# A change to a kernel

A Trainium2 kernel in raw Bass. Each change is traced through the code before it is run; then its result is given, and at the end why.

## The inputs

From the reference program:

~~~python
kernel_name = 'mk_conv_preact_d4_conv_nchw256_r4_36ddb8'
~~~

The reference program's inputs, by name, type and shape:

~~~text
x: float32 [32, 64, 56, 56]
L0_conv_W1: float32 [64, 64, 3, 3]
L0_conv_b1: float32 [64]
L0_conv_g1: float32 [64]
L0_conv_bb1: float32 [64]
L0_conv_W2: float32 [64, 64, 3, 3]
L0_conv_b2: float32 [64]
L0_conv_g2: float32 [64]
L0_conv_bb2: float32 [64]
L1_conv_bn1_g: float32 [64]
L1_conv_bn1_b: float32 [64]
L1_conv_bn1_m: float32 [64]
L1_conv_bn1_v: float32 [64]
L1_conv_conv1_w: float32 [64, 64, 3, 3]
L1_conv_bn2_g: float32 [64]
L1_conv_bn2_b: float32 [64]
L1_conv_bn2_m: float32 [64]
L1_conv_bn2_v: float32 [64]
L1_conv_conv2_w: float32 [64, 64, 3, 3]
L1_conv_threshold: float32 [1]
L2_conv_w1: float32 [32, 32, 3, 3]
L2_conv_w2: float32 [32, 32, 3, 3]
L2_conv_g1: float32 [32]
L2_conv_b1: float32 [32]
L2_conv_g2: float32 [64]
L2_conv_b2: float32 [64]
L2_conv_g3: float32 [32]
L2_conv_b3: float32 [32]
L3_conv_offset_w: float32 [18, 64, 3, 3]
L3_conv_deform_w: float32 [64, 64, 3, 3]
~~~

## The kernel

This version passes the check below. Parts that the changes do not touch are left out, as marked.

~~~python
from contextlib import ExitStack
import numpy as np
import concourse.bass as bass
from concourse import mybir
F32 = mybir.dt.float32
BF16 = mybir.dt.bfloat16
U32 = mybir.dt.uint32
ALU = mybir.AluOpType
ACT = mybir.ActivationFunctionType
AX_X = mybir.AxisListType.X
B, C, H, W = 32, 64, 56, 56
P = 128
HW = H * W
PAIRS = B // 2
ROWS = 8
CH = ROWS * W
NCH = H // ROWS
PW = W + 2
PADDED = (H + 2) * PW
TAPS = 9
# ... lines 21 to 26 left out
MAX_NORM = float(np.float32(1.0 - 1e-5))
ATANH_MAX = float(np.arctanh(np.float64(MAX_NORM)))
TY, TX = H + 2, W + 3
ENTRY = 2 * C
IMAGE_ENTRIES = TY * TX
TABLE_IMAGES = 4
PX_TILES = 2 * HW // P
# ... lines 34 to 39 stand in the diff
          'L2_conv_g1', 'L2_conv_b1', 'L2_conv_g2', 'L2_conv_b2', 'L2_conv_g3', 'L2_conv_b3']
def need(eng, sem, value):
    if not (isinstance(value, int) and value <= 0):
        eng.wait_ge(sem, value)
def pause(eng, sem, value, passed):
    if not (isinstance(value, int) and value <= 0):
        eng.wait_ge(sem, value)
        eng.sem_inc(passed, 1)
class Chain:
    def __init__(self, eng, sem, turn, steps):
        self.eng, self.sem, self.base, self.n, self.steps = eng, sem, turn * steps, 0, steps
    def then(self, ins):
        ins.then_inc(self.sem, 1)
        self.n += 1
        self.eng.wait_ge(self.sem, self.base + self.n)
    def end(self):
        assert self.n == self.steps, (self.n, self.steps)
SC = 196
RC = 2 * SC
NR = HW // RC
ROUNDS = NR // 2
# ... lines 61 to 64 left out
SCH = CH // 2
NS = HW // SCH
SUMS = 2 * NS
PART_ROWS = 64 + SUMS
def make_parts(dve, sem, turn, factor, whole, rest, middle, parts, ready):
    c = Chain(dve, sem, turn, 5)
# ... lines 71 to 77 left out
def make_quad_parts(dve, sem, turn, factor, whole, high, rest, middle, masks, parts, ready):
    c = Chain(dve, sem, turn, 4)
# ... lines 80 to 87 left out
def quad_sums(pe, ps, bank, at, select, source, k):
    for q in range(QUADS):
        c = quad_slice(q, k)
        mm = pe.matmul(ps[32 * q:32 * q + 32, bank, at:at + SC], select[:, k, :], source[:, c * SC:(c + 1) * SC],
                       start=(k == 0), stop=(k == ROUNDS - 1))
    return mm
def quad_spread(pe, ps, bank, ones, parts, d):
    for h in range(2):
        mm = pe.matmul(ps[:, bank, h * SC:(h + 1) * SC], ones[:, 2 * d + h, :], parts[:, :], start=True, stop=True)
# ... lines 97 to 105 left out
def chunk(j):
    return slice(j * CH, (j + 1) * CH)
def channel_sums(pe, out, select, source):
    for j in range(NS):
        mm = pe.matmul(out, select[:, j, :], source[:, j * SCH:(j + 1) * SCH], start=(j == 0), stop=(j == NS - 1))
    return mm
def spread_chunk(pe, out, ones, parts, j):
    for h in range(2):
        mm = pe.matmul(out[:, h * SCH:(h + 1) * SCH], ones[:, 2 * j + h, :], parts[:, :], start=True, stop=True)
    return mm
def inner(pad):
    return pad.rearrange("p (y x) -> p y x", x=PW)[:, 1:H + 1, 1:W + 1]
def inner_rows(pad, j):
    return pad.rearrange("p (y x) -> p y x", x=PW)[:, 1 + ROWS * j:1 + ROWS * (j + 1), 1:W + 1]
def window(pad, j, tap):
    dy, dx = divmod(tap, 3)
    return pad.rearrange("p (y x) -> p y x", x=PW)[:, ROWS * j + dy:ROWS * (j + 1) + dy, dx:dx + W]
# ... lines 123 to 127 left out
def rows_of(ap):
    return ap.rearrange("p (y x) -> p y x", x=W)
# ... lines 130 to 138 left out
    def sb(self, name, shape, dtype=F32):
        return self.stack.enter_context(self.nc.sbuf_tensor(self.prefix + name, shape, dtype))
    def ps(self, name, shape, dtype=F32):
        return self.stack.enter_context(self.nc.psum_tensor(self.prefix + name, shape, dtype))
    def sem(self, name):
        self.sems.append(self.nc.alloc_semaphore(self.prefix + name))
        return self.sems[-1]
def setup_phase(nc, io, k):
    with ExitStack() as stack:
# ... lines 148 to 156 left out
        spread = s.sb("spread", [PART_ROWS, NS * P])
        quad_ones = s.sb("quad_ones", [P, SLICES * P])
        max_one = s.sb("max_one", [1, 1])
        ps = s.ps("ps", [P, 8, 512])
# ... lines 161 to 168 left out
        with nc.Block() as block:
# ... lines 170 to 204 left out
            def _(dve):
# ... lines 206 to 255 left out
                for n, q in enumerate((k.q1, k.q2)):
# ... lines 257 to 261 left out
                    for b in range(2):
                        rows = slice(b * C, (b + 1) * C)
# ... lines 264 to 266 left out
                for whole, parts, taps in zip(full, (k.s1, k.s2), (TAPS, PAIR_TAPS)):
                    c.then(dve.tensor_copy(parts[0][:, :], whole[:, :]))
                    left = rest[:, 0:taps * P]
# ... lines 270 to 278 left out
def l0_conv_phase(nc, k, first):
    weights = k.w01 if first else k.w02
# ... lines 281 to 283 left out
    with ExitStack() as stack:
# ... lines 285 to 290 left out
        u = s.sb("u", [P, 2, HW])
        usq = s.sb("usq", [P, HW])
        vout = s.sb("vout", [P, HW])
        fa = s.sb("fa", [P, 8, SC])
        fb = s.sb("fb", [P, 5, SC])
        parts_a, parts_b, high, middle = (s.sb(n, [P, SC], BF16) for n in ("parts_a", "parts_b", "high", "middle"))
        st = s.sb("st", [P, 6 * NCH])
# ... lines 298 to 304 stand in the diff
        small = ps[:, SUM_A, SMALL_AT:SMALL_AT + 3]
        x_in, zeroed, x_stat, g_sum, g_ready, sd_ready = (
            s.sem(n) for n in ("x_in", "zeroed", "x_stat", "g_sum", "g_ready", "sd_ready"))
        tile_ready, sq_ready, sq2_ready, sums_a, gn_step = (
            s.sem(n) for n in ("tile_ready", "sq_ready", "sq2_ready", "sums_a", "gn_step"))
        fa_v, fa_a, factor_a, spread_a, v_written = (
            s.sem(n) for n in ("fa_v", "fa_a", "factor_a", "spread_a", "v_written"))
        conv_done, u_ready, sums_b, fb_v, fb_a, factor_b, spread_b, out_ready, stats, stored = (
            s.sem(n) for n in ("conv_done", "u_ready", "sums_b", "fb_v", "fb_a", "factor_b", "spread_b",
                               "out_ready", "stats", "stored"))
        end_v, end_a, end_pe, last_factor = (s.sem(n) for n in ("end_v", "end_a", "end_pe", "last_factor"))
        blank, filled, passed = (s.sem(n) for n in ("blank", "filled", "passed"))
        parts_a_step, parts_b_step = s.sem("parts_a_step"), s.sem("parts_b_step")
# ... lines 318 to 327 left out
        with nc.Block() as block:
            @block.sync
            def _(sp):
                def load(row):
                    sp.dma_start(xt[:, :], source[bass.ds(row, P), :]).then_inc(x_in, 16)
                def store(row):
                    halves = result[bass.ds(row, P), :].rearrange("(i c) (h n) -> h c i n", c=C, h=2)
                    for h in range(2):
                        sp.dma_start(halves[h], vout[h * C:(h + 1) * C, :].rearrange("c (i n) -> c i n", i=2)
                                     ).then_inc(stored, 16)
# ... lines 338 to 340 left out
                with sp.Fori(0, PAIRS - 2) as i:
                    src = sp.snap(i * P + 2 * P)
                    dst = sp.snap(i * P)
                    sp.wait_ge(sq_ready, i + 2)
                    load(src)
                    sp.wait_ge(out_ready, i * NR + NR)
                    store(dst)
                for i in (PAIRS - 2, PAIRS - 1):
                    sp.wait_ge(out_ready, (i + 1) * NR)
                    store(i * P)
                sp.wait_ge(stored, 32 * PAIRS)
            @block.gpsimd
            def _(pool):
                for t in vpads:
                    pool.memset(t[:, :], 0.0).then_inc(zeroed, 1)
# ... lines 356 to 366 stand in the diff
                            pool.wait_ge(tile_ready, i + 2)
                            need(pool, sums_a, i + 1)
                            pool.tensor_tensor(square2[:, :], tile[:, :], tile[:, :], ALU.mult).then_inc(sq2_ready, 1)
                    pipeline(pool, step)
            @block.scalar
            def _(act):
                scale = gm[:, 6:7] if first else k.bn1[:, 0:1]
                shift = gm[:, 7:8] if first else k.bn1[:, 1:2]
                def deviation(n):
                    act.wait_ge(g_ready, 2 * n + 1)
                    act.activation(gm[:, 5:6], gm[:, 4:5], ACT.Sqrt, bias=k.eps[:, :]).then_inc(sd_ready, 1)
                def normalise(n):
# ... lines 379 to 383 left out
                    act.activation(tile[:, :], xt[:, :], ACT.Identity if first else ACT.Relu,
                                   bias=shift, scale=scale).then_inc(tile_ready, 1)
                    need(act, sums_a, n)
                    act.activation(square[:, :], xt[:, :], ACT.Square, bias=shift, scale=scale).then_inc(sq_ready, 1)
# ... lines 388 to 400 left out
                def evacuate(i, parity, r):
# ... lines 402 to 405 left out
                    for img in range(2):
                        cols = row_chunk(ROUNDS * img + r)
                        bank = ps[:, CONV[2 * (r % 2) + img], 0:RC]
                        act.activation(u[:, parity, cols], bank, ACT.Identity, bias=conv_bias)
                        act.activation(usq[:, cols], bank, ACT.Square, bias=conv_bias).then_inc(u_ready, 1)
# ... lines 411 to 413 left out
                def step(i, parity, has):
# ... lines 415 to 431 left out
                act.activation(gm[:, 5:6], gm[:, 4:5], ACT.Sqrt, bias=k.eps[:, :]).then_inc(end_a, 1)
            @block.tensor
            def _(pe):
# ... lines 435 to 441 left out
                def sum_front(n):
                    pe.wait_ge(sq_ready, n + 1)
                    need(pe, factor_a, n)
                    for r in range(ROUNDS):
                        mm = quad_sums(pe, ps, SUM_A, 0, sel, square, r)
                    if not first:
                        pe.wait_ge(sq2_ready, n + 1)
                        for r in range(ROUNDS):
                            mm = quad_sums(pe, ps, SUM_A, SUM_A2_AT, sel, square2, r)
                    mm.then_inc(sums_a, 1)
                def convolve(i, parity, r, between):
# ... lines 453 to 455 left out
                    for tap in range(TAPS):
                        for half in range(2):
                            for img in range(2):
                                mm = pe.matmul(ps[half * C:(half + 1) * C, CONV[2 * (r % 2) + img], 0:RC],
# ... lines 460 to 674 left out
def mixed_phase(nc, k):
    with ExitStack() as stack:
# ... lines 677 to 694 left out
        ps = s.ps("ps", [P, 8, 512])
        CONV, SUM, SPREAD, SMALL = (0, 1), (2, 3, 7), (4, 5), 6
        CONV2 = CONV + SUM + CONV
        N = NCH
# ... lines 699 to 1162 left out
def sign_conv_phase(nc, k):
    with ExitStack() as stack:
# ... lines 1165 to 1171 left out
        gm = s.sb("gm", [P, 8])
        ps = s.ps("ps", [P, 8, 512])
        N, SMALL = NCH, 6
# ... lines 1175 to 1195 left out
        with nc.Block() as block:
# ... lines 1197 to 1211 left out
            def _(pool):
                for pad in spad:
                    pool.memset(pad[:, :], 0.0).then_inc(bordered, 1)
                def store(m, b):
# ... lines 1216 to 1224 left out
                    for img in range(2):
                        for odd in range(2):
                            dst = k.l2[bass.ds(m * 4 + (2 * b + img), 1), odd, :, :].rearrange("a c n -> (a c) n")
                            at = 64 * odd + 32 * img
                            pool.dma_start(dst, l2[at:at + 32, :]).then_inc(l2_stored, 16)
                turns(pool, store)
                for b in range(2):
                    pool.wait_ge(x3_stored[b], 8 * 16 * PAIRS // 2)
            @block.scalar
            def _(act):
# ... lines 1235 to 1241 left out
                def sign(m, b):
                    act.wait_ge(x3_ready, m * 2 + (b + 1))
                    need(act, conv, m * (2 * N) + (b - 1) * N)
                    act.activation(inner(spad[b][:, :]), rows_of(x3[b][:, :]), ACT.Sign).then_inc(signed, 1)
                def evacuate(chunks):
                    def part(m, b):
                        for j in chunks:
# ... lines 1249 to 1251 left out
                            act.activation(uc[:, n % 2, :], ps[:, n % 2, 0:SCH], ACT.Copy).then_inc(uc_ready, 1)
# ... lines 1253 to 1256 left out
                act.activation(gm[:, 5:6], gm[:, 4:5], ACT.Sqrt, bias=k.eps[:, :]).then_inc(end_a, 1)
            @block.tensor
            def _(pe):
                parts = [w[:, :].rearrange("p (t o) -> p t o", t=PAIR_TAPS) for w in k.s2]
                def step(m, b):
                    pe.wait_ge(signed, m * 2 + (b + 1))
                    for j in range(N):
                        n = b * N + j
                        need(pe, uc_ready, m * (2 * N) + (0 if n < 2 else n - 1))
                        for t in range(3 * PAIR_TAPS):
                            mm = pe.matmul(ps[:, n % 2, 0:SCH], parts[t % 3][:, t // 3, :],
                                           every_other_row(spad[b][:, :], j, t // 3),
                                           start=(t == 0), stop=(t == 3 * PAIR_TAPS - 1))
                        mm.then_inc(conv, 1)
                turns(pe, step)
                pe.wait_ge(end_v, 2)
                pe.matmul(ps[:, SMALL, 0:3], k.p4[:, :], st[:, 0:3], start=True, stop=True).then_inc(end_pe, 1)
            @block.vector
            def _(dve):
# ... lines 1276 to 1283 left out
                def normalise(m, b):
# ... lines 1285 to 1292 left out
                def leaky(chunks):
                    def part(m, b):
# ... lines 1295 to 1309 left out
                dve.wait_ge(stats, PAIRS)
# ... lines 1311 to 1321 left out
                c.then(dve.tensor_tensor(gm[:, 7:8], gm[:, 0:1], k.bn4[:, 0:1], ALU.mult))
                c.then(dve.tensor_tensor(k.bn4[:, 1:2], k.prm[:, 20:21], gm[:, 7:8], ALU.subtract))
                c.end()
def deform_phase(nc, io, k):
# ... lines 1326 to 1332 stand in the diff
        s = Scope(nc, stack, "e_")
        g = s.sb("g", [P, SLOTS, TAPS * CORNERS])
# ... lines 1335 to 1345 stand in the diff
        st, mv, gm = s.sb("st", [P, 6 * N]), s.sb("mv", [P, 2]), s.sb("gm", [P, 8])
        sty, fin = s.sb("sty", [C, 12 * N]), s.sb("fin", [C, 16])
# ... lines 1348 to 1369 stand in the diff
        def around(eng, stages, turn, begin, finish):
            for stage in stages:
                stage(0)
# ... lines 1373 to 1389 stand in the diff
                for dst, name in ((base, "c_base"), (index_base, "c_index"), (w_off, "w3_off"), (w_def, "w3_def")):
                    sp.dma_start(dst[:, :], io[name]).then_inc(const_in, 16)
                def prepare(n):
                    row = n * P if isinstance(n, int) else sp.snap(n * P)
                    img = n * 2 if isinstance(n, int) else sp.snap(n * 2)
                    if not isinstance(n, int):
                        pause(sp, step, n * STEPS, passed)
                        pause(sp, x3_stored, n * 16, passed)
                        pause(sp, pad_ready, n, passed)
                        pause(sp, x3_used, (n - 1) * 2, passed)
                    sp.dma_start(x3t[:, :], k.x2[bass.ds(row, P), :]).then_inc(x2_in, 16)
                    for b in range(2):
                        sp.dma_start(tmp[b * C:b * C + 32, :].rearrange("c (q n) -> c q n", q=2),
                                     k.l2[bass.ds(img + b, 1), :, :, :].rearrange("a q c n -> (a c) q n")
                                     ).then_inc(l4_in, 16)
                    row = n * P if isinstance(n, int) else sp.snap(n * P)
                    sp.wait_ge(x3_step, n * 5 + 4)
                    sp.dma_start(tmp[:, :], k.x3s_rows[bass.ds(row, P), :]).then_inc(s_in, 16)
# ... lines 1408 to 1419 stand in the diff
                    pause(sp, x3_stored, 16 * PAIRS if last else p * 16 + 32, passed)
                    pause(sp, pad_ready, PAIRS if last else p + 2, passed)
                    if last:
                        sp.wait_ge(x3_used, 2 * p)
                    for b, dst in enumerate((x3t, tmp)):
                        sp.dma_start(dst[0:C, :], k.x3[bass.ds(row + b * C, C), :]).then_inc(x3_back[b], 16)
                    row = p * P if isinstance(p, int) else sp.snap(p * P)
                    for b in range(2):
                        sp.wait_ge(x3_used, p * 2 + (b + 1))
                        sp.dma_start(io["out"][bass.ds(row + b * C, C), :],
                                     big[:, b * HW:(b + 1) * HW]).then_inc(stored[b], 16)
                prepare(0)
                with sp.Fori(0, PAIRS - 1) as p:
                    prepare(p + 1)
                    finish(p)
                finish(PAIRS - 1, last=True)
                for b in range(2):
                    sp.wait_ge(stored[b], 16 * PAIRS)
# ... lines 1438 to 1445 stand in the diff
                            out=g[:, slot, tap * CORNERS:(tap + 1) * CORNERS], out_offset=None, in_=table,
                            in_offset=bass.IndirectOffsetOnAxis(ap=index_slots[:, slot, tap:tap + 1], axis=1),
                        ).then_inc(gathered[slot], 16)
                for slot in range(SLOTS):
                    pool.wait_ge(index_ready, slot + 1)
# ... lines 1451 to 1457 stand in the diff
            def _(act):
                def normalise(n):
                    act.wait_ge(gn_s, n * 4 + 2)
# ... lines 1461 to 1548 stand in the diff
                        for b, lo, hi in runs:
                            if lo < hi:
                                rows = slice(32 * b, 32 * b + 2 * TAPS)
                                to = b * HW + lo - t * P
                                mm = pe.matmul(ps[to:to + hi - lo, PREP[half], col * 2 * TAPS:(col + 1) * 2 * TAPS],
# ... lines 1554 to 1585 stand in the diff
                    dve.wait_ge(x2_in, n * 16 + 16)
                    dve.wait_ge(l4_in, n * 32 + 32)
                    for b in range(2):
                        part = slice(b * C, b * C + 32)
                        for odd in range(2):
                            x3 = x3t[part, :].rearrange("p (y q x) -> p q y x", q=2, x=W)[:, odd]
                            l2 = tmp[part, :].rearrange("p (q y x) -> p q y x", q=2, x=W)[:, odd]
# ... lines 1593 to 1612 left out
                def positions(n):
                    c = Chain(dve, step, n, STEPS)
                    for half, (lo, hi) in enumerate(((0, 25), (25, PX_TILES))):
                        cols = slice(lo * 2 * TAPS, hi * 2 * TAPS)
                        dve.wait_ge(off_turned, n * 2 + (half + 1))
# ... lines 1618 to 1624 left out
                    c.then(dve.tensor_scalar(coord, frac, -1.0, 1.0, ALU.mult, ALU.add))
                    y0, x0 = by_tap(floor_, 2)[:, :, 0], by_tap(floor_, 2)[:, :, 1]
                    c.then(dve.scalar_tensor_tensor(flat, y0, float(TX), x0, ALU.mult, ALU.add))
# ... lines 1628 to 1641 stand in the diff
                            issue(slot, slot * TAPS)
                    else:
                        dve.tensor_copy(index_now[:, K3:K3 + GK], index_next[:, 0:GK]).then_inc(switched, 1)
                        pause(dve, switched, n * 3, passed)
                def issue(slot, start):
                    dve.tensor_copy(index_slots[:, slot, :], at(index_now, start, TAPS)).then_inc(index_ready, 1)
                def switch(turn):
# ... lines 1649 to 1676 stand in the diff
                    pause(dve, final_v, p * 3 + 1, passed)
                    c = Chain(dve, final_v, p, 3)
                    c.n = 1
                    dve.bn_aggr(fin[:, 0:2], sty[:, 0:6 * N])
                    c.then(dve.bn_aggr(fin[:, 2:4], sty[:, 6 * N:12 * N]))
                    dve.wait_ge(final_a, p * 2 + 1)
                    c.then(dve.tensor_tensor(fin[:, 6:8], fin[:, 0:4:2], fin[:, 4:6], ALU.add))
                    dve.wait_ge(final_a, p * 2 + 2)
                    for b, x3 in enumerate((x3t, tmp)):
                        dve.wait_ge(x3_back[b], p * 16 + 16)
                        part = big[:, b * HW:(b + 1) * HW]
                        dve.scalar_tensor_tensor(part, part, fin[:, 8 + b:9 + b], x3[0:C, :],
                                                 ALU.mult, ALU.add).then_inc(x3_used, 1)
                    c.end()
# ... lines 1691 to 1697 stand in the diff
        s = Scope(nc, outer, "k_")
        for name in ("x", "v1", "v2", "x2", "l1", "x3"):
            if name != "x":
                io[name] = nc.dram_tensor(f"{name}_dram", [B * C, HW], F32).ap()
        k.x, k.v1, k.v2, k.x2, k.l1, k.x3 = (io[n] for n in ("x", "v1", "v2", "x2", "l1", "x3"))
        x3s = nc.dram_tensor("x3s_dram", [B * C, HW], F32).ap()
# ... lines 1704 to 1710 stand in the diff
        k.pg, k.pd, k.pa, k.pda, k.p4, k.ident, k.ones_block = (
            s.sb(n, [P, P]) for n in ("pg", "pd", "pa", "pda", "p4", "ident", "ones_block"))
        k.prm = s.sb("prm", [P, len(PARAMS)])
# ... lines 1714 to 1735 left out
def layouts(inputs):
# ... lines 1737 to 1757 left out
    rows = a["L1_conv_conv1_w"].reshape(C, TAPS * C)
    out["w11_rows"] = np.concatenate([rows, rows])
    place = [raw_channel(j) for j in range(C)]
# ... lines 1761 to 1790 left out
    img, c = p // C, p % C
# ... lines 1792 to 1795 left out
    spread = np.zeros((PART_ROWS, NS * P), np.float32)
# ... lines 1797 to 1799 left out
    quad, part, row = p // 32, p % 32 // 8, p % 8
    quad_sel = np.zeros((P, ROUNDS, 32), np.float32)
    quad_ones = np.zeros((P, SLICES, P), np.float32)
    for n in range(ROUNDS):
        for m in range(3):
            quad_sel[p, n, 8 * m + 2 * n + img] = 1.0
        for q in range(QUADS):
            for h in range(2):
                rows = (quad == q) & (part < 3) & (row == 2 * n + h)
# ... lines 1809 to 1813 left out
    group = same & (c[:, None] // 2 == c[None, :] // 2)
# ... lines 1815 to 1821 left out
    for at in range(0, P, 32):
        for b in range(2):
            four[at:at + 32, C * b:C * b + 32] = 0.25 * np.eye(32, dtype=np.float32)
    out["c_p4"] = four
    out["c_ob"] = same.astype(np.float32)
    out["c_ident"] = eye
    pixel = np.arange(PX_TILES)[None, :, None] * P + p[:, None, None]
    tap = np.arange(TAPS)[None, None, :]
# ... lines 1830 to 1836 stand in the diff
    import concourse.bacc as bacc
    from concourse.bass_utils import run_bass_kernel_spmd
    nc = bacc.Bacc("TRN2", target_bir_lowering=False, num_devices=1)
# ... lines 1840 to 1848 left out
~~~

## The check

Each version is built for the chip and then run in the instruction-level simulator with its race detector on. The run must end, and the outputs must be finite and agree with the reference within bounds. A version can fail by a data race, a semaphore race, a deadlock, NaN or inf, wrong values, a read of memory that it has not written, or a refusal by the build. The simulator fills memory that was never written with NaN and refuses most reads of bytes that still belong to an earlier tile. The race detector takes semaphore waits and drains, with what follows from them, as order. Queue order serves between TensorE's matmuls and transposes, except in the row-tile case below; on another engine it does not order a compute instruction's write after an earlier compute instruction's read, whatever the distance. It also counts as data races, when nothing orders them, two engines on one PSUM bank and 32-partition quadrant, reads included; two matmuls from different row tiles of one tiling mode into one bank and quadrant; and two Pool instructions in which different Q7 cores both read or both write the same 16 partitions, the cores being counted from each operand's start partition. A wait on an engine's compute instruction covers its earlier compute instructions. Most reads of SBUF or PSUM bytes last written under another tensor's name are refused, padding included.

## Change 1, to the kernel above

~~~diff
--- before.py
+++ after.py
@@ -34,6 +34,7 @@
 SLOTS = 7
 GROUPS = PX_TILES // SLOTS
 CORNERS = 4 * C
+HALF_ENTRIES = TY // 2
 PARAMS = ['L0_conv_b1', 'L0_conv_g1', 'L0_conv_bb1', 'L0_conv_b2', 'L0_conv_g2', 'L0_conv_bb2',
           'L1_conv_bn1_g', 'L1_conv_bn1_b', 'L1_conv_bn1_m', 'L1_conv_bn1_v',
           'L1_conv_bn2_g', 'L1_conv_bn2_b', 'L1_conv_bn2_m', 'L1_conv_bn2_v', 'L1_conv_threshold',
@@ -298,7 +299,7 @@
         vstat = s.sb("vstat", [P, 6 * NR * PAIRS])
         mv = s.sb("mv", [P, 2])
         gm = s.sb("gm", [P, 8])
-        zeros = s.sb("zeros", [TY, TX * ENTRY // 4]) if first else None
+        zeros = s.sb("zeros", [P, IMAGE_ENTRIES // 2]) if first else None
         ps = s.ps("ps", [P, 8, 512])
         CONV, SUM_A, SUM_B, SPREAD = (0, 1, 2, 3), 4, 5, (6, 7)
         SUM_A2_AT, SMALL_AT = 256, 500
@@ -356,11 +357,12 @@
                 if first:
                     pool.memset(zeros[:, :], 0.0).then_inc(blank, 1)
                     pool.wait_ge(blank, 1)
-                    part = TX * ENTRY // 4
+                    part = IMAGE_ENTRIES // 2
                     for b in range(TABLE_IMAGES):
-                        pool.dma_start(k.table[b].rearrange("y x c -> y (x c)").rearrange("y (r n) -> y r n", n=part),
-                                       zeros[:, :].unsqueeze(1).broadcast_to([TY, 4, part])).then_inc(filled, 16)
-                    pool.wait_ge(filled, 16 * TABLE_IMAGES)
+                        rows = k.table[b].rearrange("t y x c -> (t y x c)").rearrange("(p r n) -> p r n", p=P, n=part)
+                        pool.dma_start(rows, zeros[:, :].unsqueeze(1).broadcast_to([P, 2 * TAPS, part])
+                                       ).then_inc(filled, 16)
+                        pool.wait_ge(filled, 16 * b + 16)
                 else:
                     def step(i, parity, has):
                         if has(1):
@@ -1326,7 +1328,13 @@
     K3 = PX_TILES * TAPS
     GK = SLOTS * TAPS
     N = NCH
-    FIRST, REST = range(4), range(4, N)
+    CHUNKS = [(b, taps) for b in range(2) for taps in ((0, 2), (2, 4), (4, 6), (6, 8), (8, TAPS))]
+    LAST = HALF_ENTRIES + 1
+    RUNS = [(lo, min(lo + 4, LAST)) for lo in range(0, LAST, 4)]
+    ROW_STEPS = len(CHUNKS) * len(RUNS)
+    PARTS = (((0, 1, 2), (0,)), ((3, 4), (1, 2)), ((5, 6, 7), (3, 4)), ((8, 9), (5, 6)))
+    PAIR_STORES = 2 * 16 * TAPS
+    FOLD_A, FOLD_B = 4, SLOTS - 4
     OFF_ROWS = 32 + 2 * TAPS
     STEPS = 16
     with ExitStack() as stack:
@@ -1335,11 +1343,11 @@
         index_slots = s.sb("index_slots", [P, SLOTS, TAPS], U32)
         index_next, index_now = s.sb("index_next", [P, K3], U32), s.sb("index_now", [P, K3 + GK], U32)
         w_next, w_now = s.sb("w_next", [P, K3 * 4]), s.sb("w_now", [P, K3 * 4])
-        corners = s.sb("corners", [P, TAPS, P])
+        upper = [s.sb("upper0", [C, FOLD_A * P]), s.sb("upper1", [C, FOLD_B * P])]
         x3t, tmp = s.sb("x3t", [P, HW]), s.sb("tmp", [P, HW])
-        pad = s.sb("pad", [P, PADDED])
+        pad = s.sb("pad", [P, PADDED + PW + C - W])
         big = s.sb("big", [C, 2 * HW])
-        rt = s.sb("rt", [W, 2 * (H + 3) * C])
+        rt = [s.sb(f"rt{n}", [P, 2, LAST, C]) for n in range(2)]
         base, index_base = s.sb("base", [P, 2 * K3]), s.sb("index_base", [P, K3])
         table_half = s.sb("table_half", [P, 1])
         w_off, w_def = s.sb("w_off", [P, TAPS * C]), s.sb("w_def", [P, TAPS * C])
@@ -1348,22 +1356,21 @@
         coord, floor_, frac = (tmp[:, n * 2 * K3:(n + 1) * 2 * K3] for n in range(3))
         flat = tmp[:, 6 * K3:7 * K3]
         ps = s.ps("ps", [P, 8, 512])
-        TURN, OUT, PREP, HALF, WEIGHTS = (0, 1, 2), 3, (4, 5), 6, 7
-        SMALL = PREP[1]
-        BATCHES = ((0, 4), (4, 8), (8, TAPS))
-        padv = pad[:, :].rearrange("p (y x) -> p y x", x=PW)
+        OUT, PREP, OFFSETS, WEIGHTS = (0, 1), (2, 3, 4), 6, (5, 7)
+        SMALL = OFFSETS
         (const_in, cleared, x2_in, l4_in, s_in, x3_step, x3_stored, st_s, mm_s, gn_s, sd_s, pad_ready) = (
             s.sem(n) for n in ("const_in", "cleared", "x2_in", "l4_in", "s_in", "x3_step", "x3_stored",
                                "st_s", "mm_s", "gn_s", "sd_s", "pad_ready"))
         (rows_turned, rt_ready, off_conv, off_ready, off_turned, step, index_ready) = (
             s.sem(n) for n in ("rows_turned", "rt_ready", "off_conv", "off_ready", "off_turned",
                                "coord_step", "index_ready"))
-        (weighted, added, passed, bank_done, corners_ready, out_done, out_ready) = (
-            s.sem(n) for n in ("weighted", "added", "passed", "bank_done", "corners_ready", "out_done", "out_ready"))
-        (final_v, final_a, x3_used, switched, table_stored, w_loaded) = (
-            s.sem(n) for n in ("final_v", "final_a", "x3_used", "switched", "table_stored", "w_loaded"))
+        (weighted, passed, summed, upper_ready, folded) = (
+            s.sem(n) for n in ("weighted", "passed", "summed", "upper_ready", "folded"))
+        (final_v, final_a, x3_used, switched, w_loaded) = (
+            s.sem(n) for n in ("final_v", "final_a", "x3_used", "switched", "w_loaded"))
         half_ready = s.sem("half_ready")
-        x3_back, stored = ([s.sem(f"{n}{b}") for b in range(2)] for n in ("x3_back", "stored"))
+        x3_back, stored, table_stored = ([s.sem(f"{n}{b}") for b in range(2)]
+                                         for n in ("x3_back", "stored", "table_stored"))
         gathered = [s.sem(f"gathered{n}") for n in range(SLOTS)]
         def at(buffer, start, width):
             return buffer[:, start:start + width] if isinstance(start, int) else buffer[:, bass.ds(start, width)]
@@ -1373,17 +1380,16 @@
             with eng.Fori(0, PAIRS - 1) as p:
                 begin(p)
                 for n, stage in enumerate(stages):
-                    with eng.Fori(n, n + 1) as group:
-                        turn(p, group)
+                    turn(p, n, first=(n == 0))
                     stage(p + 1)
-                with eng.Fori(len(stages), GROUPS) as group:
-                    turn(p, group)
+                turn(p, GROUPS - 1)
                 finish(p)
             begin(PAIRS - 1)
-            with eng.Fori(0, GROUPS - 1) as group:
-                turn(PAIRS - 1, group)
-            turn(PAIRS - 1, GROUPS - 1, last=True)
+            for n in range(GROUPS):
+                turn(PAIRS - 1, n, first=(n == 0), last=(n == GROUPS - 1))
             finish(PAIRS - 1)
+        def stores_before(c):
+            return sum(2 * 16 * (hi - lo) for b, (lo, hi) in CHUNKS[c % 2:c:2])
         with nc.Block() as block:
             @block.sync
             def _(sp):
@@ -1408,12 +1414,15 @@
                     sp.wait_ge(x3_step, n * 5 + 5)
                     sp.dma_start(k.x3[bass.ds(row, P), :], x3t[:, :]).then_inc(x3_stored, 16)
                     img = n * 2 % TABLE_IMAGES if isinstance(n, int) else sp.snap((n % 2) * 2)
-                    sp.wait_ge(rt_ready, n * (H // 4) + H // 4)
-                    for b in range(2):
-                        src = bass.AP(tensor=rt, offset=b * (H + 3) * C,
-                                      ap=[[2 * (H + 3) * C, W], [C, TY], [1, ENTRY]])
-                        dst = k.table[bass.ds(img + b, 1), :, 1:W + 1, :].rearrange("a y x c -> x (a y) c")
-                        sp.dma_start(dst, src).then_inc(table_stored, 16)
+                    for c, (b, taps) in enumerate(CHUNKS):
+                        sp.wait_ge(rt_ready, n * ROW_STEPS + (c + 1) * len(RUNS))
+                        for tap in range(*taps):
+                            for h in range(2):
+                                src = bass.AP(tensor=rt[c % 2], offset=(h * C * 2 + tap - taps[0]) * LAST * C,
+                                              ap=[[2 * LAST * C, W], [C, HALF_ENTRIES], [1, ENTRY]])
+                                dst = k.table[bass.ds(img + b, 1), tap, h * HALF_ENTRIES:(h + 1) * HALF_ENTRIES,
+                                              1:W + 1, :].rearrange("a y x c -> x (a y) c")
+                                sp.dma_start(dst, src).then_inc(table_stored[c % 2], 16)
                 def finish(p, last=False):
                     row = p * P if isinstance(p, int) else sp.snap(p * P)
                     pause(sp, step, PAIRS * STEPS if last else p * STEPS + 2 * STEPS, passed)
@@ -1438,8 +1447,7 @@
             @block.gpsimd
             def _(pool):
                 pool.memset(pad[:, :], 0.0).then_inc(cleared, 1)
-                pool.memset(rt[:, :], 0.0).then_inc(cleared, 1)
-                table = k.table.rearrange("b y x c -> (b y x c)").rearrange("(n c) -> n c", c=CORNERS)
+                table = k.table.rearrange("b t y x c -> (b t y x c)").rearrange("(n c) -> n c", c=CORNERS)
                 def gather(slot):
                     for tap in range(TAPS):
                         pool.indirect_dma_start(
@@ -1451,7 +1459,7 @@
                     gather(slot)
                 with pool.Fori(1, PAIRS * GROUPS) as r:
                     for slot in range(SLOTS):
-                        pool.wait_ge(bank_done, (r - 1) * (3 * SLOTS) + (3 * slot + 3))
+                        pool.wait_ge(summed, (r - 1) * SLOTS + (slot + 1))
                         pause(pool, index_ready, r * SLOTS + (slot + 1), passed)
                         gather(slot)
             @block.scalar
@@ -1461,88 +1469,106 @@
                     act.activation(gm[:, 5:6], gm[:, 4:5], ACT.Sqrt, bias=k.eps[:, :]).then_inc(sd_s, 1)
                     act.wait_ge(gn_s, n * 4 + 4)
                     if isinstance(n, int):
-                        act.wait_ge(cleared, 2)
+                        act.wait_ge(cleared, 1)
                     else:
                         act.wait_ge(off_conv, n * N)
-                    act.activation(inner(pad[:, :]), rows_of(x3t[:, :]), ACT.Identity, bias=gm[:, 7:8],
+                    act.activation(inner(pad[:, 0:PADDED]), rows_of(x3t[:, :]), ACT.Identity, bias=gm[:, 7:8],
                                    scale=gm[:, 6:7]).then_inc(pad_ready, 1)
-                def columns(n):
-                    if not isinstance(n, int):
-                        act.wait_ge(table_stored, n * 32)
-                    by_row = rt[:, :].rearrange("p (i y c) -> p y i c", i=2, c=C)
-                    for q in range(H // 4):
-                        act.wait_ge(rows_turned, n * (H // 4) + (q + 1))
-                        act.activation(by_row[:, 1 + 4 * q:5 + 4 * q, :, :],
-                                       ps[0:W, PREP[q % 2], :].rearrange("p (y i c) -> p y i c", y=4, i=2),
-                                       ACT.Copy).then_inc(rt_ready, 1)
+                def project(n, chunks):
+                    for c in chunks:
+                        lo_tap, hi_tap = CHUNKS[c][1]
+                        need(act, table_stored[c % 2], n * PAIR_STORES + stores_before(c))
+                        for m, (lo, hi) in enumerate(RUNS):
+                            turn_no = c * len(RUNS) + m
+                            act.wait_ge(rows_turned, n * ROW_STEPS + (turn_no + 1))
+                            width = (hi - lo) * (hi_tap - lo_tap) * C
+                            act.activation(rt[c % 2][:, 0:hi_tap - lo_tap, lo:hi, :].rearrange("p t y c -> p y t c"),
+                                           ps[:, PREP[turn_no % 3], 0:width].rearrange(
+                                               "p (y t c) -> p y t c", t=hi_tap - lo_tap, c=C),
+                                           ACT.Copy).then_inc(rt_ready, 1)
                 def offsets(n, chunks):
                     if chunks[0] == 0:
                         act.wait_ge(x3_stored, n * 16 + 16)
                     for j in chunks:
                         act.wait_ge(off_conv, n * N + (j + 1))
-                        act.activation(x3t[0:OFF_ROWS, chunk(j)], ps[0:OFF_ROWS, PREP[j % 2], 0:CH],
+                        act.activation(x3t[0:OFF_ROWS, chunk(j)], ps[0:OFF_ROWS, OFFSETS, 0:CH],
                                        ACT.Copy).then_inc(off_ready, 1)
+                def prepare(part):
+                    def stage(n):
+                        project(n, part[0])
+                        offsets(n, part[1])
+                    return stage
                 def begin(p):
-                    for b in range(2):
-                        need(act, stored[b], p * 16)
                     act.wait_ge(switched, p * 3 + 2)
-                def turn(p, group, last=False):
+                def weights(p, group):
+                    if group >= 2:
+                        act.wait_ge(weighted, p * PX_TILES + group * SLOTS)
+                    act.activation(ps[:, WEIGHTS[group % 2], 0:GK * 4], w_now[:, group * GK * 4:(group + 1) * GK * 4],
+                                   ACT.Copy).then_inc(w_loaded, 1)
+                def lift(r, which):
+                    act.wait_ge(summed, r * SLOTS + (FOLD_A if which == 0 else SLOTS))
+                    act.wait_ge(folded, r * 2 + (which + 1))
+                    width = upper[which].shape[1]
+                    act.activation(upper[which][:, :], ps[C:P, OUT[which], 0:width], ACT.Copy).then_inc(upper_ready, 1)
+                def turn(p, group, first=False, last=False):
                     r = p * GROUPS + group
-                    act.wait_ge(weighted, r * (SLOTS * 6))
-                    act.activation(ps[:, WEIGHTS, 0:SLOTS * TAPS * 4],
-                                   at(w_now, group * (SLOTS * TAPS * 4), SLOTS * TAPS * 4),
-                                   ACT.Copy).then_inc(w_loaded, 1)
-                    for slot in range(SLOTS):
-                        t = p * PX_TILES + group * SLOTS + slot
-                        for bank in range(3):
-                            taps = range(4 * bank, min(4 * bank + 4, TAPS))
-                            act.wait_ge(bank_done, t * 3 + (bank + 1))
-                            if bank == 0:
-                                act.wait_ge(out_done, t)
-                            act.activation(corners[:, taps[0]:taps[-1] + 1, :],
-                                           ps[:, TURN[bank], 0:len(taps) * P].rearrange("p (k x) -> p k x", x=P),
-                                           ACT.Copy).then_inc(corners_ready, 1)
-                        act.wait_ge(out_done, t + 1)
-                        start = group * (SLOTS * P) + slot * P
-                        act.activation(at(big, start, P), ps[0:C, OUT, 0:P], ACT.Copy).then_inc(out_ready, 1)
+                    if first:
+                        weights(p, 0)
+                    if group < GROUPS - 1:
+                        weights(p, group + 1)
+                    if not first:
+                        lift(r - 1, 1)
+                    lift(r, 0)
                 def finish(p):
+                    lift(p * GROUPS + (GROUPS - 1), 1)
                     act.wait_ge(final_v, p * 3 + 2)
                     act.activation(fin[:, 4:6], fin[:, 1:4:2], ACT.Sqrt, scale=HW / (HW - 1.0)).then_inc(final_a, 1)
                     act.wait_ge(final_v, p * 3 + 3)
                     act.activation(fin[:, 8:10], fin[:, 6:8], ACT.Sigmoid).then_inc(final_a, 1)
-                around(act, (normalise, columns, lambda n: offsets(n, FIRST), lambda n: offsets(n, REST),
-                             lambda n: None), turn, begin, finish)
+                around(act, (normalise, *(prepare(part) for part in PARTS), lambda n: None), turn, begin, finish)
             @block.tensor
             def _(pe):
                 w_o = w_off[:, :].rearrange("p (t o) -> p t o", t=TAPS)
-                w_d = w_def[:, :].rearrange("p (t o) -> p t o", t=TAPS)
                 pe.wait_ge(const_in, 4 * 16)
                 def means(n):
                     pe.wait_ge(st_s, n * 2 + 2)
                     pe.matmul(ps[:, SMALL, 0:2], k.pg[:, :], mv[:, :], start=True, stop=True)
                     pe.matmul(ps[:, SMALL, 2:3], k.pd[:, :], mv[:, 0:1], start=True, stop=True).then_inc(mm_s, 1)
-                def columns(n):
-                    pe.wait_ge(pad_ready, n + 1)
-                    need(pe, step, n * STEPS)
-                    for q in range(H // 4):
-                        if q >= 2:
-                            pe.wait_ge(rt_ready, n * (H // 4) + (q - 1))
-                        for y in range(4):
-                            mm = pe.matmul(ps[0:W, PREP[q % 2], y * P:(y + 1) * P],
-                                           padv[:, 1 + 4 * q + y, 1:W + 1], k.ident[:, :], start=True, stop=True)
-                        mm.then_inc(rows_turned, 1)
+                def project(n, chunks):
+                    if chunks[0] == 0:
+                        pause(pe, pad_ready, n + 1, passed)
+                        pause(pe, step, n * STEPS, passed)
+                    for c in chunks:
+                        b, (lo_tap, hi_tap) = CHUNKS[c]
+                        image, cols = slice(b * C, (b + 1) * C), (hi_tap - lo_tap) * C
+                        for m, (lo, hi) in enumerate(RUNS):
+                            turn_no = c * len(RUNS) + m
+                            if turn_no >= 3:
+                                pause(pe, rt_ready, n * ROW_STEPS + (turn_no - 2), passed)
+                            for y in range(lo, hi):
+                                for h in range(2):
+                                    first = (y + h * HALF_ENTRIES) * PW + 1
+                                    mm = pe.matmul(ps[h * C:(h + 1) * C, PREP[turn_no % 3],
+                                                      (y - lo) * cols:(y - lo + 1) * cols],
+                                                   pad[image, first:first + C], w_def[image, lo_tap * C:hi_tap * C],
+                                                   start=True, stop=True)
+                            mm.then_inc(rows_turned, 1)
                 def offsets(n, chunks):
                     for j in chunks:
-                        if j < 2:
-                            pe.wait_ge(rt_ready, n * (H // 4) + H // 4)
-                        else:
-                            pe.wait_ge(off_ready, n * N + (j - 1))
+                        if j:
+                            pe.wait_ge(off_ready, n * N + j)
                         for tap in range(TAPS):
-                            mm = pe.matmul(ps[0:C, PREP[j % 2], 0:CH], w_o[:, tap, :], window(pad[:, :], j, tap),
+                            mm = pe.matmul(ps[0:C, OFFSETS, 0:CH], w_o[:, tap, :], window(pad[:, 0:PADDED], j, tap),
                                            start=(tap == 0), stop=(tap == TAPS - 1))
                         mm.then_inc(off_conv, 1)
+                def prepare(part):
+                    def stage(n):
+                        project(n, part[0])
+                        offsets(n, part[1])
+                    return stage
                 def turn_offsets(n):
                     pe.wait_ge(off_ready, n * N + N)
+                    pe.wait_ge(rt_ready, n * ROW_STEPS + ROW_STEPS)
                     for t in range(PX_TILES):
                         half, col = divmod(t, 25)
                         runs = [(b, max(t * P - b * HW, 0), min((t + 1) * P - b * HW, HW)) for b in range(2)]
@@ -1554,32 +1580,28 @@
                                                x3t[rows, lo:hi], k.ident[rows, rows], start=True, stop=True)
                         if t in (24, PX_TILES - 1):
                             mm.then_inc(off_turned, 1)
-                def turn(p, group, last=False):
+                def turn(p, group, first=False, last=False):
+                    r = p * GROUPS + group
                     for slot in range(SLOTS):
-                        t = p * PX_TILES + group * SLOTS + slot
-                        pe.wait_ge(corners_ready, t * 3)
-                        for tap in range(TAPS):
-                            if tap % 4 == 0:
-                                pe.wait_ge(added, t * 3 + (tap // 4 + 1))
-                            mm = pe.transpose(ps[:, TURN[tap // 4], (tap % 4) * P:(tap % 4 + 1) * P],
-                                              g[:, slot, tap * CORNERS:tap * CORNERS + 2 * C], k.ident[:, :])
-                            if tap % 4 == 3 or tap == TAPS - 1:
-                                mm.then_inc(bank_done, 1)
-                        for tap in range(TAPS):
-                            if tap % 4 == 0:
-                                pe.wait_ge(corners_ready, t * 3 + (tap // 4 + 1))
-                            if tap == 0:
-                                pe.wait_ge(out_ready, t)
-                            mm = pe.matmul(ps[0:C, OUT, 0:P], w_d[:, tap, :], corners[:, tap, :],
-                                           start=(tap == 0), stop=(tap == TAPS - 1))
-                        mm.then_inc(out_done, 1)
+                        which, place = divmod(slot, FOLD_A)
+                        pe.wait_ge(weighted, r * SLOTS + (slot + 1 + SLOTS))
+                        if place == 0:
+                            pe.wait_ge(folded, r * 2 + (which + 1))
+                        for n in range(2 * TAPS):
+                            mm = pe.matmul(ps[:, OUT[which], place * P:(place + 1) * P],
+                                           g[:, slot, n * 2 * C:(n + 1) * 2 * C], k.ident[:, :],
+                                           start=(n == 0), stop=(n == 2 * TAPS - 1))
+                        mm.then_inc(summed, 1)
                 none = lambda p: None
-                around(pe, (means, columns, lambda n: offsets(n, FIRST), lambda n: offsets(n, REST), turn_offsets),
-                       turn, none, none)
+                around(pe, (means, *(prepare(part) for part in PARTS), turn_offsets), turn, none, none)
             @block.vector
             def _(dve):
                 by_tap = lambda buffer, width: buffer.rearrange("p (n w) -> p n w", w=width)
                 dve.memset(table_half[:, :], 0.0).then_inc(half_ready, 1)
+                for n in range(2):
+                    dve.memset(fin[:, 2 * n:2 * n + 2], 0.0).then_inc(folded, 1)
+                for slot in range(SLOTS):
+                    dve.memset(sty[:, slot:slot + 1], 0.0).then_inc(weighted, 1)
                 dve.wait_ge(half_ready, 1)
                 dve.wait_ge(const_in, 4 * 16)
                 def normalise(n):
@@ -1628,14 +1650,15 @@
                     c.then(dve.tensor_scalar(flat, flat, float(ENTRY), table_half[:, 0:1], ALU.mult, ALU.add))
                     c.then(dve.tensor_tensor(index_next[:, :], flat, index_base[:, :], ALU.add))
                     c.then(dve.tensor_scalar(table_half[:, :], table_half[:, :], -1.0,
-                                             float(2 * IMAGE_ENTRIES * ENTRY), ALU.mult, ALU.add))
+                                             float(2 * TAPS * IMAGE_ENTRIES * ENTRY), ALU.mult, ALU.add))
                     w4 = by_tap(w_next[:, :], 4)
                     for side, xs in enumerate((coord, frac)):
                         for lower, ys in enumerate((coord, frac)):
                             c.then(dve.tensor_tensor(w4[:, :, 2 * side + lower], by_tap(xs, 2)[:, :, 1],
                                                      by_tap(ys, 2)[:, :, 0], ALU.mult))
                     c.end()
-                    pause(dve, table_stored, n * 32 + 32, passed)
+                    for b in range(2):
+                        pause(dve, table_stored[b], n * PAIR_STORES + PAIR_STORES, passed)
                     if isinstance(n, int):
                         switch(0)
                         for slot in range(SLOTS):
@@ -1649,28 +1672,31 @@
                     dve.tensor_copy(index_now[:, 0:K3], index_next[:, :]).then_inc(switched, 1)
                     dve.tensor_copy(w_now[:, :], w_next[:, :]).then_inc(switched, 1)
                     dve.wait_ge(switched, turn * 3 + 2)
-                def turn(p, group, last=False):
+                def fold(r, group, which):
+                    width = upper[which].shape[1]
+                    dve.wait_ge(upper_ready, r * 2 + (which + 1))
+                    dve.tensor_tensor(at(big, group * (SLOTS * P) + which * (FOLD_A * P), width),
+                                      ps[0:C, OUT[which], 0:width], upper[which][:, :], ALU.add).then_inc(folded, 1)
+                def turn(p, group, first=False, last=False):
                     r = p * GROUPS + group
                     dve.wait_ge(w_loaded, r + 1)
                     for slot in range(SLOTS):
-                        t = r * SLOTS + slot
                         dve.wait_ge(gathered[slot], r * (16 * TAPS) + 16 * TAPS)
                         if not last:
                             issue(slot, group * GK + (GK + slot * TAPS))
-                        sides = g[:, slot, :].rearrange("p (k s n c) -> p k s n c", s=2, n=2, c=C)
-                        w4 = ps[:, WEIGHTS, slot * TAPS * 4:(slot + 1) * TAPS * 4].rearrange(
-                            "p (k s n) -> p k s n", s=2, n=2)
-                        for n, (lo, hi) in enumerate(BATCHES):
-                            left = sides[:, lo:hi, 0, :, :]
-                            half = ps[:, HALF, 0:(hi - lo) * 2 * C].rearrange("p (k n c) -> p k n c", n=2, c=C)
-                            spread = lambda side: w4[:, lo:hi, side, :].unsqueeze(3).broadcast_to([P, hi - lo, 2, C])
-                            need(dve, added, t * 3 + n)
-                            dve.tensor_tensor(half, sides[:, lo:hi, 1, :, :], spread(1), ALU.mult).then_inc(weighted, 1)
-                            dve.tensor_tensor(left, left, spread(0), ALU.mult).then_inc(weighted, 1)
-                            dve.wait_ge(weighted, t * 6 + (2 * n + 2))
-                            dve.tensor_tensor(left, left, half, ALU.add).then_inc(added, 1)
+                        corners = g[:, slot, :].rearrange("p (n c) -> p n c", c=C)
+                        w = ps[:, WEIGHTS[group % 2], slot * (TAPS * 4):(slot + 1) * (TAPS * 4)]
+                        dve.tensor_tensor(corners, corners, w.unsqueeze(2).broadcast_to([P, TAPS * 4, C]),
+                                          ALU.mult).then_inc(weighted, 1)
+                        if slot in (0, FOLD_A) and not first:
+                            fold(r - 1, group - 1, slot // FOLD_A)
+                    if first:
+                        for b in range(2):
+                            need(dve, stored[b], p * 16)
                 def finish(p):
-                    dve.wait_ge(out_ready, p * PX_TILES + PX_TILES)
+                    for which in range(2):
+                        fold(p * GROUPS + (GROUPS - 1), GROUPS - 1, which)
+                    dve.wait_ge(folded, p * (2 * GROUPS) + (2 * GROUPS + 2))
                     for j in range(2 * N):
                         ins = dve.bn_stats(sty[:, 6 * j:6 * j + 6], big[:, j * CH:(j + 1) * CH])
                     ins.then_inc(final_v, 1)
@@ -1691,7 +1717,7 @@
                     if not isinstance(p, int):
                         switch(p + 1)
                 none = lambda p: None
-                around(dve, (normalise, none, none, none, positions), turn, none, finish)
+                around(dve, (normalise, none, none, none, none, positions), turn, none, finish)
 def build(nc, io):
     with ExitStack() as outer, ExitStack() as early:
         k = Kept()
@@ -1704,7 +1730,7 @@
         k.x3s_rows = x3s
         k.x3s = x3s.rearrange("(b i j) n -> b i j n", i=16, j=4)
         k.l2 = nc.dram_tensor("l2_dram", [B, 2, 32, HW // 2], F32).ap()
-        k.table = nc.dram_tensor("table_dram", [TABLE_IMAGES, TY, TX, ENTRY], F32).ap()
+        k.table = nc.dram_tensor("table_dram", [TABLE_IMAGES, TAPS, TY, TX, ENTRY], F32).ap()
         k.sel, k.bsel = s.sb("sel", [P, NS * SUMS]), s.sb("bsel", [PART_ROWS, NS * P], BF16)
         k.quad_sel, k.quad_ones = s.sb("quad_sel", [P, ROUNDS * 32]), s.sb("quad_ones", [P, SLICES * P], BF16)
         k.masks = s.sb("masks", [P, 2])
@@ -1830,7 +1856,7 @@
     y = pixel % HW // W - 1 + tap // 3
     x = pixel % HW % W - 1 + tap % 3
     out["c_base"] = np.stack([y, x], -1).astype(np.float32).reshape(P, -1)
-    index = (pixel // HW * IMAGE_ENTRIES + TX + 1) * ENTRY + 0 * tap
+    index = ((pixel // HW * TAPS + tap) * IMAGE_ENTRIES + TX + 1) * ENTRY
     out["c_index"] = index.astype(np.float32).reshape(P, -1)
     return out
 def kernel(**inputs):
~~~

### Trace

1. Hunks in order.
 - HALF_ENTRIES = 58//2 = 29.
 - zeros becomes [128, 1711]; the fill covers the nine-tap table.
 - Deform constants: CHUNKS, RUNS, ROW_STEPS, PARTS, PAIR_STORES, FOLD_A and FOLD_B.
 - Buffers: corners goes, upper0/1 arrive, pad grows by 66, rt becomes two buffers.
 - Banks: OUT (0,1), PREP (2,3,4), OFFSETS=SMALL=6, WEIGHTS (5,7). Semaphores summed, upper_ready, folded; table_stored doubled.
 - `around`: groups unrolled, six stages.
 - Sync stores per chunk; Pool waits summed; Act projects and lifts; PE projects pad by w_def and sums corners through ident; DVE multiplies in place and folds.
 - Table shape, table_half and c_index gain TAPS.

2. Fill. Per image, 9·3422·128 = 128·18·1711, so "(p r n)" divides with r=18. The source broadcasts [128, 18, 1711]. `pool.wait_ge(filled, 16 * b + 16)` counts exactly. Columns 0, 57 and 58 stay zero later.

3. Space. New per partition: rt 2·15360, upper 2048+1536, pad +264 = 34568 bytes. Old: rt 30208 + corners 4608 = 34816. The deform phase shrinks by 248 bytes; zeros drops from 7552 to 6844.

4. Projection geometry. LAST=30, RUNS has 8 entries, ROW_STEPS=80. The widest run is 4·2·64 = 512 fp32, one bank. The last row read is y=29, h=1: `first` = 58·58+1 = 3365, ending at 3429 of 3430 columns. Pool clears all of pad, so nothing unwritten is read. Lanes 56..63 of each half hold surplus columns; the store takes W=56 partitions. w_def on partitions 64..127 must repeat the channel weights; its layout line is not printed, but the old contraction of the (row, channel) corner sum against `w_d[:, tap, :]` required that repeat.

5. rt coverage without the removed memset. Each chunk writes all 128 partitions, its own taps and rows 0..29. The store reads [C,29],[1,128], which is rows 0..29 of one tap, from partition h·64: the offset h·C·2·LAST·C is 64 whole rows. Entries 57 hold rows 57 and 58, both zero. Everything read is written.

6. rt reuse. Even chunks carry 2+2+1+2+2 = 9 taps and odd ones 9, so 288 per pair each, matching PAIR_STORES. For c=2, stores_before is 64; for c=9 it is 4 earlier odd chunks, 8 taps, 256. Could later stores fill the count? No: chunk c's stores wait for its rt_ready, which Act produces only after that wait. Sync and Act form no cycle, since Act waits on chunk c-2.

7. PREP banks. PE turn 3 waits rt_ready 1, the evacuation of turn 0. Within a pair, row tiles 0 and 64 (images 0, 1) share a bank only across turns at least three apart, ordered through this wait. Does pad get overwritten under project? Act waits off_conv n·7, whose last matmul follows chunks 8 and 9 on PE.

8. Bank 6 now serves means and offsets. j=0 has no wait of its own; its project stage waited pad_ready, which follows the DVE's reading of means. Later j wait off_ready j. The next means comes after turn_offsets waited all seven evacuations.

9. Indices. The largest table offset is 36·3422·128 = 15768576, below 2^24, so fp32 holds it. table_half toggles 0 and 2·9·3422·128. c_index carries (image·9+tap). Gather order side, row, channel matches w4 index 2·side+lower.

10. weighted. Seven memsets start it at 7. PE waits r·7+slot+8: slot 0 of r=0 needs 8, the first multiply. Act weights(p,2) needs p·49+14 = group 0 finished; group 6 needs p·49+42, group 4 finished. Bank 5 or 7 is free each time. Groups 0 and 1 come after `switched` p·3+2, after the previous pair's finish. DVE's multiply has one PSUM input.

11. Fold. folded starts at 2. PE r=0 waits 1 and 2; r=1 slot 0 waits 3 = fold(0,0), slot 4 waits 4 = fold(0,1). Lift (r,0) waits summed r·7+4 and folded 2r+1, so upper0 was read. Act reads partitions 64..127, DVE later 0..63. PE cannot rewrite the bank before the fold, which waits upper_ready. Widths are 512 and 384. DVE's last wait is p·14+16 = 2+14(p+1), exact.

12. Deadlock in the fold? At r, DVE slot 0 multiplies before fold(r-1,0), which needs the lift from Act's turn r-1. Slot 4 multiplies, then fold(r-1,1) needs Act's turn r, whose earlier weights wait asks only group g-1. PE slot 4 follows that fold. Act's stage work runs after its lift(r,0), PE's after turn r, so the stages meet. In `finish` Act lifts (last,1) and DVE folds both. No cycle.

13. Moved wait. Act's stored wait left begin; DVE has `need(dve, stored[b], p * 16)` at the end of group 0, and the first fold into big for that pair is in group 1. Sync stores p-1 after x3_used of finish(p-1), which DVE has passed. That orders big.

14. Sums. 18 matmuls of g[128 px, 128] against ident accumulate nine taps and two sides; partitions 64..127 hold the lower row, added by fold. As the Trainium skill's PSUM page says, a start clears a bank's bits, not data; place 1 starts after place 0 has finished, so no open group is lost.

15. Gather reuse. Pool waits summed (r-1)·7+slot+1; that PE sum follows weighted, so g is read and written out. Stores of pair p+1 into the half of p-1 follow PE turn(p,1), after all gathers of p-1 were waited by DVE.

16. sty and fin memsets precede later DVE writes; the wait on folded in finish covers them. Semaphore totals stay modest, and stage lists are all six long, with 7 groups.

17. The riskiest new access is PE's rewriting of OUT under two readers on Act and DVE; `pe.wait_ge(folded, r * 2 + (which + 1))` closes it, since fold itself waits on the lift. No fault was found; the residue is unprinted lines such as the w_def layout. The forecast is a pass.

Verdict before the run: it passes the check (chance of passing: 83 in 100).

### Result

The version passed the check. It also gave the right result on a Trainium2 chip.

## Why change 1 passed

A near version failed with a data race:

~~~text
PsumBankConflict: PSUM bank conflict (core 0): DVE READ(e_ps) and the earlier Activation WRITE(e_ps) both use PSUM bank 7, partitions 0-31, and nothing orders them: the earlier instruction is Activation instruction #1498 and engine DVE is only synchronized with Activation instructions through #1492.
Prior Instruction I-11951 : ACT Activation wait:S[e_weighted]>=R[Activation_tmp_11948] out=[dt.float32@e_ps_set+3800:[[4096, 128], [1, 36]]] in=[dt.float32@e_w_now_set+216:[[1764, 128], [1, 36]], 0, 1, 0] func=ActivationFunctionType.Copy  update:S[e_w_loaded]++1
[cut]
~~~

From that version to this one (the hunks that bear on the fault; 4 others are left out):

~~~diff
--- before.py
+++ after.py
@@ -1358,5 +1357,5 @@
         flat = tmp[:, 6 * K3:7 * K3]
         ps = s.ps("ps", [P, 8, 512])
-        OUT, PREP, OFFSETS, WEIGHTS = (0, 1), (2, 3, 4, 5), 6, 7
+        OUT, PREP, OFFSETS, WEIGHTS = (0, 1), (2, 3, 4), 6, (5, 7)
         SMALL = OFFSETS
         (const_in, cleared, x2_in, l4_in, s_in, x3_step, x3_stored, st_s, mm_s, gn_s, sd_s, pad_ready) = (
@@ -1387,8 +1386,6 @@
                 finish(p)
             begin(PAIRS - 1)
-            turn(PAIRS - 1, 0, first=True)
-            with eng.Fori(1, GROUPS - 1) as group:
-                turn(PAIRS - 1, group)
-            turn(PAIRS - 1, GROUPS - 1, last=True)
+            for n in range(GROUPS):
+                turn(PAIRS - 1, n, first=(n == 0), last=(n == GROUPS - 1))
             finish(PAIRS - 1)
         def stores_before(c):
@@ -1504,9 +1501,9 @@
                 def begin(p):
                     act.wait_ge(switched, p * 3 + 2)
-                def weights(r, start, slots):
-                    for slot in slots:
-                        act.wait_ge(weighted, r * SLOTS + (slot + 1))
-                        act.activation(ps[:, WEIGHTS, slot * (TAPS * 4):(slot + 1) * (TAPS * 4)],
-                                       at(w_now, start + slot * (TAPS * 4), TAPS * 4), ACT.Copy).then_inc(w_loaded, 1)
+                def weights(p, group):
+                    if group >= 2:
+                        act.wait_ge(weighted, p * PX_TILES + group * SLOTS)
+                    act.activation(ps[:, WEIGHTS[group % 2], 0:GK * 4], w_now[:, group * GK * 4:(group + 1) * GK * 4],
+                                   ACT.Copy).then_inc(w_loaded, 1)
                 def lift(r, which):
                     act.wait_ge(summed, r * SLOTS + (FOLD_A if which == 0 else SLOTS))
@@ -1516,9 +1513,10 @@
                 def turn(p, group, first=False, last=False):
                     r = p * GROUPS + group
-                    start = group * GK * 4
-                    weights(r, start, range(FOLD_A))
+                    if first:
+                        weights(p, 0)
+                    if group < GROUPS - 1:
+                        weights(p, group + 1)
                     if not first:
                         lift(r - 1, 1)
-                    weights(r, start, range(FOLD_A, SLOTS))
                     lift(r, 0)
                 def finish(p):
@@ -1682,11 +1680,11 @@
                 def turn(p, group, first=False, last=False):
                     r = p * GROUPS + group
+                    dve.wait_ge(w_loaded, r + 1)
                     for slot in range(SLOTS):
                         dve.wait_ge(gathered[slot], r * (16 * TAPS) + 16 * TAPS)
                         if not last:
                             issue(slot, group * GK + (GK + slot * TAPS))
-                        dve.wait_ge(w_loaded, r * SLOTS + (slot + 1))
                         corners = g[:, slot, :].rearrange("p (n c) -> p n c", c=C)
-                        w = ps[:, WEIGHTS, slot * (TAPS * 4):(slot + 1) * (TAPS * 4)]
+                        w = ps[:, WEIGHTS[group % 2], slot * (TAPS * 4):(slot + 1) * (TAPS * 4)]
                         dve.tensor_tensor(corners, corners, w.unsqueeze(2).broadcast_to([P, TAPS * 4, C]),
                                           ALU.mult).then_inc(weighted, 1)
~~~

The easiest place to break is the weights that Act copies into PSUM while DVE multiplies from them.

In the near version every slot had its own 36 columns of bank 7. DVE waited only for its slot's `w_loaded`, and Act's `weighted` wait cleared only the previous use of the slot being written. The message shows this. 3800 − 7·512 = 216 = 6·36, so Act was writing slot 6. DVE was synchronised only through #1492, six instructions earlier, so it was likely reading slot 0 of the same group. The columns are disjoint but the bank and quadrant are shared. The check counts that as a conflict, and the PSUM skill page says the same of the chip.

Here `WEIGHTS` is banks 5 and 7, alternating by `group % 2`, and one copy fills a whole group. `dve.wait_ge(w_loaded, r + 1)` stands before the group's reads. Act writes group g+1 while DVE may read group g, in the other bank. `act.wait_ge(weighted, p * PX_TILES + group * SLOTS)` frees the bank: less the seven initial memsets, it demands every multiply up to the group two before. Groups 0 and 1 are held by `switched`, which DVE raises after the previous pair's multiplies.

The trace in hindsight. The forecast was right. Step 10 decided it: "group 6 needs p·49+42, group 4 finished" recounts as 42 − 7 = 35 = five groups, so bank 5 is free for group 6. Step 17 ranks the OUT banks as the riskiest access, while the near version broke at the weight banks; step 10 had closed those. Step 4 rested on left-out lines for the repeated `w_def` rows; the right result, in the simulator and on the chip, settles that doubt.

To carry over. When one engine refills PSUM while another reads it slot by slot, check the waits per bank and quadrant, not per column range.
